# Start-up order of the parameter and first-chunk loads, the Vector engine's matching prologue, and the pacing of the weight stream

A Trainium2 kernel in raw Bass, reviewed for correctness before it was run.

## The reference

~~~python
import numpy as np
import jax
import jax.numpy as jnp
def _softmax(x, axis=-1):
    return jax.nn.softmax(x, axis=axis)
def _gelu(x):
    return jax.nn.gelu(x, approximate=True)
def _silu(x):
    return jax.nn.silu(x)
def _sigmoid(x):
    return jax.nn.sigmoid(x)
def _layernorm(x, axis=-1, eps=1e-05):
    m = jnp.mean(x, axis=axis, keepdims=True)
    v = jnp.var(x, axis=axis, keepdims=True)
    return (x - m) / jnp.sqrt(v + eps)
def _scatter_add(tgt, idx, src, axis=0):
    return tgt.at[idx].add(src)
def _segment_sum(src, seg, n):
    return jax.ops.segment_sum(src, seg, n)
kernel_name = 'mk_macaron_d1_jaxref_r4_7e7b45'
def setup_inputs(seed: int=0):
    np.random.seed(seed)
    _w = jnp.asarray
    def _L0_attn_setup():
        import jax, jax.numpy as jnp
        import numpy as np
        DT = 0.01
        DAMP_MIN = 0.0005
        BATCH, SEQ, D_IN, N_STATE = (16, 512, 256, 128)
        key = jax.random.key(seed)
        k1, k2, k3, k4, k5 = jax.random.split(key, 5)
        u = jax.random.normal(k1, (BATCH, SEQ, D_IN), jnp.float32)
        A_real = jnp.minimum(jax.random.normal(k2, (N_STATE,), jnp.float32) * 0.1 - DAMP_MIN, -DAMP_MIN)
        A_imag = jax.random.normal(k3, (N_STATE,), jnp.float32)
        B = jax.random.normal(k4, (N_STATE, D_IN), jnp.float32) * 0.02
        C = jax.random.normal(k5, (D_IN, N_STATE), jnp.float32) * 0.02
        return {'u': u, 'A_real': A_real, 'A_imag': A_imag, 'B': B, 'C': C}
    _L0_attn_in = _L0_attn_setup()
    def _L0_ffn_setup():
        import jax, jax.numpy as jnp
        import numpy as np
        B, S, D, E, F = (2, 512, 256, 8, 1024)
        key = jax.random.key(seed)
        ks = jax.random.split(key, 4)
        return {'hidden_states': jax.random.normal(ks[0], (B, S, D), dtype=jnp.float32), 'Wr': jax.random.normal(ks[1], (D, E), dtype=jnp.float32) * (1.0 / np.sqrt(D)), 'W1': jax.random.normal(ks[2], (E, D, F), dtype=jnp.float32) * (1.0 / np.sqrt(D)), 'b1': jnp.zeros((E, F), dtype=jnp.float32), 'W2': jax.random.normal(ks[3], (E, F, D), dtype=jnp.float32) * (1.0 / np.sqrt(F)), 'b2': jnp.zeros((E, D), dtype=jnp.float32)}
    _L0_ffn_in = _L0_ffn_setup()
    _d = {'L0_attn_u': _L0_attn_in['u'], 'L0_attn_A_real': _L0_attn_in['A_real'], 'L0_attn_A_imag': _L0_attn_in['A_imag'], 'L0_attn_B': _L0_attn_in['B'], 'L0_attn_C': _L0_attn_in['C'], 'L0_ffn_Wr': _L0_ffn_in['Wr'], 'L0_ffn_W1': _L0_ffn_in['W1'], 'L0_ffn_b1': _L0_ffn_in['b1'], 'L0_ffn_W2': _L0_ffn_in['W2'], 'L0_ffn_b2': _L0_ffn_in['b2']}
    _x0 = _d['L0_attn_u']
    _d['L0_attn_u'] = jax.random.normal(jax.random.fold_in(jax.random.key(seed), 1), (1, 4096, 256), dtype=_x0.dtype)
    del _x0
    return _d
def reference(L0_attn_u, L0_attn_A_real, L0_attn_A_imag, L0_attn_B, L0_attn_C, L0_ffn_Wr, L0_ffn_W1, L0_ffn_b1, L0_ffn_W2, L0_ffn_b2):
    def _L0_attn_ref(u, A_real, A_imag, B, C):
        import jax, jax.numpy as jnp
        import numpy as np
        DT = 0.01
        DAMP_MIN = 0.0005
        BATCH, SEQ, D_IN, N_STATE = (16, 512, 256, 128)
        dt = jnp.float32(DT)
        a = (A_real + 1j * A_imag).astype(jnp.complex64)
        denom = 1.0 - dt / 2 * a
        a_disc = (1.0 + dt / 2 * a) / denom
        B_disc = jnp.sqrt(dt) * B.astype(jnp.complex64) / denom[:, None]
        Bu = jnp.einsum('btd,nd->tbn', u, B_disc)
        def step(h, bu_t):
            h = a_disc * h + bu_t
            return (h, h)
        h0 = jnp.zeros((u.shape[0], a.shape[0]), jnp.complex64)
        _, hs = jax.lax.scan(step, h0, Bu)
        y = jnp.einsum('tbn,dn->btd', hs.real, C)
        return y
    def _L0_ffn_ref(hidden_states, Wr, W1, b1, W2, b2):
        import jax, jax.numpy as jnp
        import numpy as np
        B, S, D, E, F = (2, 512, 256, 8, 1024)
        b, s, d = hidden_states.shape
        e = Wr.shape[1]
        x = hidden_states.reshape(b * s, d)
        router_logits = x @ Wr
        router_probs = jax.nn.softmax(router_logits, axis=-1)
        expert_idx = jnp.argmax(router_probs, axis=-1)
        p_max = jnp.max(router_probs, axis=-1, keepdims=True)
        def expert_mlp(w1, bb1, w2, bb2):
            h = jax.nn.gelu(x @ w1 + bb1, approximate=False)
            return h @ w2 + bb2
        outs = jax.vmap(expert_mlp)(W1, b1, W2, b2)
        onehot = jax.nn.one_hot(expert_idx, e, dtype=x.dtype)
        next_states = jnp.einsum('te,etd->td', onehot, outs)
        out = p_max * next_states
        return out.reshape(b, s, d)
    x = L0_attn_u
    x = x + 0.5 * _L0_ffn_ref(_layernorm(x, axis=-1), L0_ffn_Wr, L0_ffn_W1, L0_ffn_b1, L0_ffn_W2, L0_ffn_b2)
    x = x + _L0_attn_ref(_layernorm(x, axis=-1), L0_attn_A_real, L0_attn_A_imag, L0_attn_B, L0_attn_C)
    x = x + 0.5 * _L0_ffn_ref(_layernorm(x, axis=-1), L0_ffn_Wr, L0_ffn_W1, L0_ffn_b1, L0_ffn_W2, L0_ffn_b2)
    return x
_drawn_inputs = setup_inputs
def setup_inputs(seed=0):
    import zlib
    import numpy as np
    out = dict(_drawn_inputs(seed))
    spreads = {'L0_ffn_b1': (0.0, 0.279), 'L0_ffn_b2': (0.0, 0.1)}
    factors = {}
    for name, (base, spread) in spreads.items():
        noise = np.random.default_rng([zlib.crc32(name.encode()), seed]).standard_normal(out[name].shape)
        drawn = base * np.exp(spread * noise) if base else spread * noise
        out[name] = jnp.asarray(drawn.astype(out[name].dtype))
    for name, factor in factors.items():
        out[name] = (out[name] * factor).astype(out[name].dtype)
    return out
~~~

## The kernel before

This version passed the check below.

Parts that the change does not touch are left out, as marked.

~~~python
from contextlib import ExitStack
import concourse.bass as bass
from concourse import mybir
F32 = mybir.dt.float32
F16 = mybir.dt.float16
BF16 = mybir.dt.bfloat16
I32 = mybir.dt.int32
U32 = mybir.dt.uint32
U8 = mybir.dt.uint8
ALU = mybir.AluOpType
ACT = mybir.ActivationFunctionType
AX = mybir.AxisListType.X
ABSMAX = bass.bass_isa.ReduceOp.absmax
P = 128
T = 4096
D = 256
DC = D // P
E = 8
F = 1024
FC = F // P
N = 128
NJ = T // P
CH = 512
CT = CH // P
NC = T // CH
NT = NJ + E - 1
LATE = 4
XS = 5
GR = 8
RING = 6
EPS = 1e-5
DT = 0.01
BIG = 8192.0
SX = 2.0 ** 10
TOP = 2.0 ** 14
HB = float(D)
EXPONENT = 0x7F800000
TINY = 1e-30
WE = DC * F
WB = 2 * WE * 2
LAG = 4
TURNS = NT // RING
AHEAD = 2
def hold(engine, held, sem, value):
    engine.wait_ge(sem, value)
    if not isinstance(value, int):
        engine.sem_inc(held, 1)
def tile(turn, k):
    turn, k = turn + k // RING, k % RING
    return turn * RING + k, k, turn
def over_tiles(engine, step):
    for k in range(RING):
        step(0, k)
    with engine.Fori(1, TURNS) as it:
        for k in range(RING):
            step(it, k)
    for k in range(NT - TURNS * RING):
        step(TURNS, k)
def chunk(turn, k):
    turn, k = turn + k // 2, k % 2
    return turn * 2 + k, k, turn
def before(q, end):
    return not isinstance(q, int) or q < end
def has(q, n):
    return not isinstance(q, int) or q >= n
class Chain:
    def __init__(self, engine, sem, held=None):
# ... lines 68 to 74 left out
    def over_chunks(self, step):
# ... lines 76 to 78 left out
        first = self.n - start
        with self.engine.Fori(1, NC // 2 - 1) as it:
            self.turns, self.n = it * first, start
            step(it, 0)
            step(it, 1)
            assert self.n - start == first
        self.turns, self.n = 0, start + first * (NC // 2 - 1)
        step(NC // 2 - 1, 0)
        step(NC // 2 - 1, 1)
def macaron(nc, A):
    u, out = A["L0_attn_u"][0], A["out"][0]
    x1_dram = nc.dram_tensor("x_after_ffn1", [T, D], F32, kind="Internal").ap()
    rec_dram = {ph: nc.dram_tensor(f"records_{ph}", [T, 4], F32, kind="Internal").ap() for ph in (1, 2)}
    x2_dram = nc.dram_tensor("x_after_ssm", [T, D], F32, kind="Internal").ap()
    ctx = ExitStack()
    with ctx:
        def sb(name, shape, dt=F32):
            return ctx.enter_context(nc.sbuf_tensor(name, shape, dt))
        def sem(name):
            return ctx.enter_context(nc.semaphore(name))
        ARENA = 15872
# ... lines 100 to 111 left out
        mhalf = sb("mhalf", [P, CT])
        wr = sb("wr", [P, DC, E])
        bt = sb("bt", [P, DC, N])
        ct = sb("ct", [P, D])
        b1t = sb("b1t", [P, E * FC])
        ev = sb("ev", [P, 24])
        turn = sb("turn", [P, 2, CH])
# ... lines 119 to 122 left out
        wall2 = sb("wall2", [P, 2, 2])
        b1max = sb("b1max", [P, E])
        b1all = sb("b1all", [P, E])
        wall = sb("wall", [P, 2 * E])
# ... lines 127 to 137 left out
        def view(at, *shape, dt=F32):
# ... lines 139 to 145 left out
            if len(shape) == 1:
                return a
            return a.rearrange("p (" + " ".join(names) + ") -> p " + " ".join(names),
                               **{n: s for n, s in zip(names, shape)})
        xc = [view(8192 + k * CT * D, CT, D) for k in range(2)]
        xnc = [view(10240 + k * CT * D, CT, D) for k in range(2)]
        xtc = view(12288, DC, CH)
        sval = view(8192, NJ, 2, NT, dt=BF16)
        q1 = view(9472, NJ, NT, dt=BF16)
        onerow = view(10240, NJ, P, dt=BF16)
        rt = [view(14336 + 256 * k, E * NJ) for k in range(6)]
        hb = [view(k * 1024, FC, P) for k in range(2)]
        hs = [view(2048 + k * 1024, 2, FC, P, dt=F16) for k in range(2)]
        xg = [view(4096 + k * D, D) for k in range(RING)]
        xng = [view(5632 + k * D, D) for k in range(2)]
        xts = [view(6144 + k * 256, 2, DC, P, dt=F16) for k in range(2)]
        og = [view(6656 + k * D, D) for k in range(2)]
        b2b = view(7168, E * D)
        xs = [view(k * CT * D, CT, D) for k in range(XS)]
        uns = [view(5120 + k * CT * D, CT, D) for k in range(2)]
        uts = view(7168, DC, CH)
        xn3 = [view(8192 + k * CT * D, CT, D) for k in range(2)]
        xt3 = view(10240, DC, CH)
        mod = view(11264, 2, CH)
        aa = view(12288, 2, CH)
# ... lines 171 to 183 left out
        bank = [ctx.enter_context(nc.psum_tensor(f"bank{k}", [P, 512], F32)) for k in range(8)]
        par_in = sem("par_in")
        xload = [sem(f"xload{k}") for k in range(2)]
        wload = [sem(f"wload{k}") for k in range(4)]
        iota_done = sem("iota_done")
        const_done = sem("const_done")
        par_t = sem("par_t")
        par_sb = sem("par_sb")
        dve_chain = sem("dve_chain")
        pool_chain = sem("pool_chain")
# ... lines 194 to 198 left out
        s_nb = sem("s_nb")
        s_zi = sem("s_zi")
        s_zr = sem("s_zr")
        s_ar = sem("s_ar")
        s_nb3 = sem("s_nb3")
        a_xn = sem("a_xn")
        a_t = sem("a_t")
        a_xt = sem("a_xt")
        a_lg = sem("a_lg")
        a_lgsb = sem("a_lgsb")
        w_max = sem("w_max")
        w_all = sem("w_all")
        w_sc = sem("w_sc")
        w_hi = sem("w_hi")
        w_ws = sem("w_ws")
        w_lo = sem("w_lo")
        w_lo_dve = sem("w_lo_dve")
        s_gs = sem("s_gs")
        s_mi = sem("s_mi")
        b1_max = sem("b1_max")
        b1_all = sem("b1_all")
        inv_done = sem("inv_done")
        S = {}
        for ph in (1, 2):
            S[ph] = {k: sem(f"{k}_{ph}") for k in (
                "diff exps onehot counts rec_ready rec_stored pos row rowused sorted_sb b2in gidx sidx xn turned "
                "xt_hi xt m1 gelu h_hi hsplit m2 o_chain o").split()}
            S[ph]["gath"] = [sem(f"gath{k}_{ph}") for k in range(RING)]
            S[ph]["scat"] = [sem(f"scat{k}_{ph}") for k in range(RING)]
        sx = [sem(f"s_load{k}") for k in range(XS)]
        s_store = [sem(f"s_store{k}") for k in range(XS)]
        s_stats, s_un, s_ut, s_uts, s_g, s_in, s_hr, s_y, s_x2, s_st3, s_xn3, s_t3, s_xt3, s_lg, s_lgsb = (
            sem(n) for n in ("s_stats s_un s_ut s_uts s_g s_in s_hr s_y s_x2 s_st3 s_xn3 s_t3 s_xt3 s_lg "
                             "s_lgsb").split())
        W1 = A["L0_ffn_W1"].rearrange("e (c p) f -> e p c f", p=P)
        W2 = A["L0_ffn_W2"].rearrange("e (c p) d -> e p c d", p=P)
        u_chunks = u.rearrange("(n i p) d -> n p i d", p=P, i=CT)
        x1_chunks = x1_dram.rearrange("(n i p) d -> n p i d", p=P, i=CT)
        x2_chunks = x2_dram.rearrange("(n i p) d -> n p i d", p=P, i=CT)
        ENTRY = NC // 2
        def in_slot(k):
            return len(range(k, NT, RING))
        def later(it):
            return not (isinstance(it, int) and it == 0)
        def at(q, n):
            return bass.ds(q * n, n)
        def weight_parts(e, which):
            a = big[:, bass.ds(e * (2 * WB) + which * WB, WB)].bitcast(F16)
            if which == 0:
                a = a.rearrange("p (h w) -> p h w", h=2)
            else:
                a = a.rearrange("p (f h d) -> p h f d", f=FC, h=2)
            return a[:, 0], a[:, 1]
        def pool_splits(k, which):
            return {(0, 0): 0, (1, 0): 1, (1, 1): 2}.get((k, which))
        def raw(e, which):
            a = big[:, bass.ds(e * (2 * WB) + (which + LAG) * WB, WB)].bitcast(F32)
            return a if which == 0 else a.rearrange("p (f d) -> p f d", f=FC)
        braw = view(14336, D)
        craw = view(14592, DC, N)
        b1raw = view(14848, P)[0:E * FC]
        araw = sb("araw", [P, 2])
        NPAR = 6
        block = ctx.enter_context(nc.Block())
        @block.sync
        def _(sp):
            sp.dma_start(araw[:, 0:1], A["L0_attn_A_real"].unsqueeze(1)).then_inc(par_in, 16)
            sp.dma_start(araw[:, 1:2], A["L0_attn_A_imag"].unsqueeze(1)).then_inc(par_in, 16)
            sp.dma_start(braw, A["L0_attn_B"]).then_inc(par_in, 16)
            sp.dma_start(craw, A["L0_attn_C"].rearrange("(c p) n -> p c n", p=P)).then_inc(par_in, 16)
            sp.dma_start(wr[:], A["L0_ffn_Wr"].rearrange("(c p) e -> p c e", p=P)).then_inc(par_in, 16)
            sp.dma_start(b1raw, A["L0_ffn_b1"].rearrange("e (c p) -> (e c) p", p=P)).then_inc(par_in, 16)
            def load_x(turn, k):
                c, k, turn = chunk(turn, k)
                if has(c, 2):
                    sp.wait_ge(a_xn, c - 1)
                sp.dma_start(xc[k], u_chunks[bass.ds(c, 1)].squeeze(0)).then_inc(xload[k], 16)
            def load_weights(turn, k):
                e, k, turn = chunk(turn, k)
                for which, W in enumerate((W1, W2)):
                    sp.dma_start(big[:, bass.ds(e * (2 * WB) + (which + LAG) * WB, WB)].bitcast(F32)
                                 .rearrange("p (c f) -> p c f", c=W.shape[2]),
                                 W[bass.ds(e, 1)].squeeze(0)).then_inc(wload[2 * k + which], 16)
            def entry(turn, k):
                c = chunk(turn, k)[0]
                if before(c, NC - 1):
                    load_weights(turn, k + 1)
                if before(c, NC - 2):
                    load_x(turn, k + 2)
            load_x(0, 0)
            load_weights(0, 0)
            load_x(0, 1)
            Chain(sp, None).over_chunks(entry)
            def load_b2(ph):
                sp.wait_ge(S[ph]["sorted_sb"], 1)
                if ph == 1:
                    sp.wait_ge(w_lo, 3 * E // 2)
                    sp.wait_ge(w_lo_dve, E // 2)
                sp.dma_start(b2b, A["L0_ffn_b2"].rearrange("e d -> (e d)").partition_broadcast(P)) \
                    .then_inc(S[ph]["b2in"], 16)
            def store_records(ph):
                sp.wait_ge(S[ph]["rec_ready"], 1)
                sp.dma_start(rec_dram[ph].rearrange("(p j) k -> p j k", p=P), records[:]).then_inc(S[ph]["rec_stored"], 16)
            store_records(1)
            load_b2(1)
            for k in range(RING):
                sp.wait_ge(S[1]["scat"][k], 16 * in_slot(k))
            for c in range(XS):
                sp.dma_start(xs[c], x1_chunks[c]).then_inc(sx[c], 16)
            for c in range(NC):
                sp.wait_ge(s_x2, c + 1)
                sp.dma_start(x2_chunks[c], xs[c % XS]).then_inc(s_store[c % XS], 16)
                new = c - 1 + XS
                if c >= 1 and new < NC:
                    sp.wait_ge(s_store[new % XS], 16 * (new // XS))
                    sp.wait_ge(s_xn3, c)
                    sp.dma_start(xs[new % XS], x1_chunks[new]).then_inc(sx[new % XS], 16)
            store_records(2)
            load_b2(2)
            for k in range(RING):
                sp.wait_ge(S[2]["scat"][k], 16 * in_slot(k))
        @block.gpsimd
        def _(pool):
            chain = Chain(pool, pool_chain, pool_held)
            pool.iota(iota_i[:], [[1, P]], base=0, channel_multiplier=0).then_inc(iota_done, 1)
            pool.iota(part_i[:], [[0, 1]], base=0, channel_multiplier=1).then_inc(iota_done, 1)
            pool.memset(mhalf[:], -0.5).then_inc(iota_done, 1)
            hold(pool, pool_held, iota_done, 3)
            def inv_std(slot, means, to, ready, n, done):
                hold(pool, pool_held, ready, n)
                chain.link(pool.tensor_tensor(to, ve[:, slot, :], mhalf[:], ALU.pow))
                pool.tensor_tensor(nb[:, slot, :], means, to, ALU.mult).then_inc(done, 1)
            def entry_std(turn, k):
                c, k, turn = chunk(turn, k)
                if has(c, 2):
                    hold(pool, pool_held, a_xn, c - 1)
                inv_std(k, nmean[:, at(c, CT)], rstd[:, at(c, CT)], a_stats, c + 1, a_nb)
# ... lines 336 to 344 left out
            def entry(turn, k):
                c = chunk(turn, k)[0]
                if before(c, NC - 1):
                    entry_std(turn, k + 1)
                hold(pool, pool_held, w_max, 2 * c + 2)
                pool.partition_all_reduce(wall2[:, k, :], wmax2[:, k, :], P, ABSMAX).then_inc(w_all, 1)
                if has(c, 1):
                    low_parts(turn, k - 1)
            entry_std(0, 0)
            hold(pool, pool_held, rho_in, 1)
            pool.tensor_tensor(ev[:, 13:14], ev[:, 12:13], mhalf[:, 0:1], ALU.pow).then_inc(rho_out, 1)
            chain.over_chunks(entry)
            hold(pool, pool_held, b1_max, 1)
            pool.partition_all_reduce(b1all[:], b1max[:], P, ABSMAX).then_inc(b1_all, 1)
            low_parts(NC // 2 - 1, 1)
            def ffn(ph, src, dst):
# ... lines 361 to 370 left out
                def fetch(turn, k):
                    q, k, turn = tile(turn, k)
                    if has(q, RING):
                        hold(pool, pool_held, s["o"], q - RING + 1)
                    pool.tensor_copy(gidx[:, k, :], sorti[:, at(q, 1), 0:2].squeeze(1)).then_inc(s["gidx"], 1)
# ... lines 376 to 379 left out
                def norm(turn, k):
                    q, k, turn = tile(turn, k)
                    if has(q, 2):
                        hold(pool, pool_held, s["turned"], q - 1)
                    hold(pool, pool_held, s["gath"][k], turn * 32 + 32)
# ... lines 385 to 394 left out
                def step(turn, k):
                    q = tile(turn, k)[0]
                    if has(q, AHEAD):
                        norm(turn, k - AHEAD)
                    if has(q, RING):
                        scatter(turn, k - RING)
                    fetch(turn, k)
# ... lines 402 to 429 left out
        def _(act):
# ... lines 431 to 436 left out
            def entry_rows(turn, k):
                c, k, turn = chunk(turn, k)
                if has(c, 2):
                    hold(act, act_held, a_t, c - 1)
                normalise(k, xc[k], xnc[k], lambda i: rstd[:, bass.ds(c * CT + i, 1)], a_nb, c + 1, a_xn)
            def entry(turn, k):
# ... lines 443 to 445 left out
                hold(act, act_held, a_t, c + 1)
                if has(c, 1):
                    hold(act, act_held, a_lg, c)
                for d in range(DC):
                    last = act.copy(xtc[:, d, :], bank[2 * k + d][:])
                last.then_inc(a_xt, 1)
                hold(act, act_held, w_sc, c + 1)
                for which in range(2):
# ... lines 454 to 456 left out
                    n = pool_splits(k, which)
                    if has(c, 2):
                        if n is None:
                            hold(act, act_held, w_lo_dve, turn)
                        else:
                            hold(act, act_held, w_lo, turn * 3 + n - 2)
                    act.activation(hi, src, ACT.Copy, scale=scale).then_inc(w_hi, 1)
                    if n is not None:
                        act.activation(src, src, ACT.Copy, scale=scale).then_inc(w_ws, 1)
            entry_rows(0, 0)
            Chain(act, None).over_chunks(entry)
            def ffn(ph):
# ... lines 469 to 474 left out
                def step(turn, k):
                    q, k, turn = tile(turn, k)
                    e = act.value_load(eid[0:1, at(q, 1)], min_val=0, max_val=E - 1)
                    for half in range(2):
                        act.wait_ge(s["m1"], q * 2 + half + 1)
                        if half == 0 and (not isinstance(q, int) or q >= 2):
                            act.wait_ge(s["hsplit"], q * 2 - 2)
                        for f in range(half * 4, half * 4 + 4):
                            src = bank[2 * (k % 2) + half][:, (f % 4) * P:(f % 4 + 1) * P]
                            last = act.activation(hb[k % 2][:, f, :], src, ACT.Gelu,
                                                  bias=b1t[:, bass.ds(e * FC + f, 1)], scale=inv1[:, bass.ds(e, 1)])
                        last.then_inc(s["gelu"], 1)
                over_tiles(act, step)
            ffn(1)
            act.activation(spare[:], mhalf[:, 0:1], ACT.Exp)
            for c in range(-2, NC + 2):
                if 0 <= c + 1 < NC:
                    act.wait_ge(s_ut, c + 2)
                    if c >= 0:
                        act.wait_ge(s_g, c + 1)
                    for d in range(DC):
                        last = act.copy(uts[:, d, :], bank[d][:])
                    last.then_inc(s_uts, 1)
                if c >= 2:
                    d3 = c - 2
                    if d3 >= 2:
                        act.wait_ge(s_t3, d3 - 1)
                    normalise(2 + d3 % 2, xs[d3 % XS], xn3[d3 % 2], lambda i: rstd[:, d3 * CT + i:d3 * CT + i + 1],
                              s_nb3, d3 + 1, s_xn3)
                if 0 <= c + 1 < NC:
                    act.wait_ge(s_g, c + 2)
                    if c >= 0:
                        act.wait_ge(s_mi, c + 1)
                        act.wait_ge(s_in, c + 1)
                    act.copy(gs, bank[4][:]).then_inc(s_gs, 1)
                if c >= 2:
                    act.wait_ge(s_t3, d3 + 1)
                    if d3 >= 1:
                        act.wait_ge(s_lg, d3)
                    for d in range(DC):
                        last = act.copy(xt3[:, d, :], bank[2 + d][:])
                    last.then_inc(s_xt3, 1)
                for n in {-2: (0, 1), -1: ()}.get(c, (c + 2,) if c + 2 < NC else ()):
                    if n >= 2:
                        act.wait_ge(s_ut, n - 1)
                    normalise(n % 2, xs[n % XS], uns[n % 2], lambda i: rs[:, n % 2, i:i + 1], s_nb, n + 1, s_un)
            ffn(2)
        @block.vector
        def _(dve):
            chain = Chain(dve, dve_chain, dve_held)
            link = chain.link
            dve.wait_ge(iota_done, 2)
            dve.tensor_copy(iota_r[:], iota_i[:])
            link(dve.tensor_copy(part[:], part_i[:]))
            dve.tensor_scalar(ident[:], iota_r[:], part[:], None, ALU.is_equal).then_inc(const_done, 1)
            dve.tensor_scalar(earlier[:], iota_r[:], part[:], None, ALU.is_gt)
            dve.memset(ones[:], 1.0)
            dve.memset(one[:], 1.0)
            dve.tensor_scalar(rev[:], iota_r[:, 0:E], -1.0, float(E), ALU.mult, ALU.add)
            dve.tensor_scalar(tile_start[:], iota_r[:, 0:NJ], float(P), -BIG, ALU.mult, ALU.add)
            dve.tensor_copy(iota_b[:], iota_r[:])
            dve.memset(records[:, :, 3], 0.0)
            dve.wait_ge(par_t, 1)
            dve.tensor_copy(bt[:], bank[4][:, 0:DC * N].rearrange("p (c n) -> p c n", c=DC))
            dve.tensor_copy(ct[:], bank[4][:, DC * N:DC * N + D]).then_inc(par_sb, 1)
            link(dve.tensor_copy(b1t[:], bank[5][:, 0:E * FC]))
            dve.tensor_reduce(b1max[:], b1t[:].rearrange("p (e c) -> p e c", c=FC), AX, ALU.max,
                              apply_absolute_value=True).then_inc(b1_max, 1)
            def row_stats(src, k, means, done):
                for i in range(CT):
                    last = dve.bn_stats(stats[:, k, i, :], src[:, i, :])
                link(last)
                for i in range(CT):
                    last = dve.bn_aggr(mv[:, k, i, :], stats[:, k, i, :])
                link(last)
                dve.tensor_scalar(means, mv[:, k, :, 0], -1.0, None, ALU.mult)
                dve.tensor_scalar(ve[:, k, :], mv[:, k, :, 1], EPS, None, ALU.add).then_inc(done, 1)
            def entry_stats(turn, k):
                c, k, turn = chunk(turn, k)
                dve.wait_ge(xload[k], turn * 16 + 16)
                if has(c, 2):
                    dve.wait_ge(a_nb, c - 1)
                row_stats(xc[k], k, nmean[:, at(c, CT)], a_stats)
            def entry_logits(turn, k):
                c, k, turn = chunk(turn, k)
                dve.wait_ge(a_lg, c + 1)
                dve.tensor_copy(logits[:, at(c, CT), :],
                                bank[6 + k][:, 0:CT * E].rearrange("p (i e) -> p i e", e=E)).then_inc(a_lgsb, 1)
            def entry(turn, k):
                c = chunk(turn, k)[0]
                if before(c, NC - 1):
                    entry_stats(turn, k + 1)
                for which in range(2):
                    dve.wait_ge(wload[2 * k + which], turn * 16 + 16)
                    dve.tensor_reduce(wmax2[:, k, which:which + 1],
                                      big[:, bass.ds(c * (2 * WB) + (which + LAG) * WB, WB)].bitcast(F32),
                                      AX, ALU.max, apply_absolute_value=True).then_inc(w_max, 1)
                if has(c, 1):
                    entry_logits(turn, k - 1)
                if k == 1:
                    hi, lo = weight_parts(c - 1, 1)
                    dve.wait_ge(w_hi, 2 * c)
                    dve.scalar_tensor_tensor(lo, raw(c - 1, 1), wscale[:, bass.ds(c * 2 - 1, 1)], hi,
                                             ALU.mult, ALU.subtract).then_inc(w_lo_dve, 1)
                two = at(c, 2)
                dve.wait_ge(w_all, c + 1)
                link(dve.tensor_scalar(wall[:, two], wall2[:, k, :], TINY, None, ALU.max))
                link(dve.tensor_scalar(wpow[:, two].bitcast(I32), wall[:, two].bitcast(I32), EXPONENT, None,
                                       ALU.bitwise_and))
                link(dve.reciprocal(wscale[:, two], wpow[:, two]))
                dve.tensor_scalar(wscale[:, two], wscale[:, two], TOP, None, ALU.mult).then_inc(w_sc, 1)
            entry_stats(0, 0)
            col = lambda k: ev[:, k:k + 1]
            link(dve.tensor_scalar(ev[:, 0:2], araw[:], DT / 2, None, ALU.mult))
            dve.tensor_scalar(col(2), col(0), -1.0, 1.0, ALU.mult, ALU.add)
            dve.tensor_scalar(col(3), col(0), 1.0, None, ALU.add)
            link(dve.tensor_tensor(col(4), col(1), col(1), ALU.mult))
            dve.scalar_tensor_tensor(col(5), col(2), col(2), col(4), ALU.mult, ALU.add)
            link(dve.scalar_tensor_tensor(col(6), col(3), col(2), col(4), ALU.mult, ALU.subtract))
            dve.reciprocal(col(7), col(5))
            link(dve.tensor_tensor(col(8), col(2), col(3), ALU.add))
            link(dve.tensor_tensor(col(9), col(8), col(1), ALU.mult))
            dve.tensor_tensor(col(10), col(6), col(7), ALU.mult)
            link(dve.tensor_tensor(col(11), col(9), col(7), ALU.mult))
            dve.tensor_scalar(col(14), col(2), col(7), DT ** 0.5, ALU.mult, ALU.mult)
            dve.tensor_scalar(col(15), col(1), col(7), DT ** 0.5, ALU.mult, ALU.mult)
            link(dve.tensor_tensor(col(16), col(10), col(10), ALU.mult))
            dve.scalar_tensor_tensor(col(12), col(11), col(11), col(16), ALU.mult, ALU.add).then_inc(rho_in, 1)
            dve.wait_ge(rho_in, 1)
            dve.wait_ge(rho_out, 1)
            dve.tensor_tensor(rho[:], col(12), col(13), ALU.mult)
            dve.tensor_scalar(turn[:, 0, 0:1], col(10), col(13), None, ALU.mult)
            link(dve.tensor_scalar(turn[:, 1, 0:1], col(11), col(13), None, ALU.mult))
            chain.over_chunks(entry)
            entry_logits(NC // 2 - 1, 1)
            dve.wait_ge(a_lgsb, NC)
            def double(n):
                c0, s0 = turn[:, 0, 0:n], turn[:, 1, 0:n]
                cn, sn = turn[:, 0, n - 1:n], turn[:, 1, n - 1:n]
                dve.tensor_scalar(back[:, 0, 0:n], s0, sn, None, ALU.mult)
                link(dve.tensor_scalar(back[:, 1, 0:n], c0, sn, None, ALU.mult))
                dve.scalar_tensor_tensor(turn[:, 0, n:2 * n], c0, cn, back[:, 0, 0:n], ALU.mult, ALU.subtract)
                link(dve.scalar_tensor_tensor(turn[:, 1, n:2 * n], s0, cn, back[:, 1, 0:n], ALU.mult, ALU.add))
            def readout(part):
                col_a, col_b, how = (0, 1, ALU.subtract) if part == 0 else (1, 0, ALU.add)
                tmp = aa[:, part, :]
                link(dve.tensor_scalar(tmp, turn[:, col_b, :], col(15), None, ALU.mult))
                link(dve.scalar_tensor_tensor(back[:, part, :], turn[:, col_a, :], col(14), tmp, ALU.mult, how))
            def product_scales():
                dve.wait_ge(b1_all, 1)
                w2x = lambda t, k: t[:, 0:2 * E].rearrange("p (e k) -> p k e", k=2)[:, k, :]
                link(dve.scalar_tensor_tensor(hpow[:], w2x(wall, 0), HB, b1all[:], ALU.mult, ALU.add))
                link(dve.tensor_scalar(hpow[:].bitcast(I32), hpow[:].bitcast(I32), EXPONENT, None, ALU.bitwise_and))
                link(dve.reciprocal(hscale[:], hpow[:]))
                dve.tensor_scalar(hscale[:], hscale[:], TOP, None, ALU.mult)
# ... lines 630 to 633 left out
            def route(ph):
# ... lines 635 to 637 left out
                swap = lambda a: a.rearrange("p (e j) -> p j e", e=E)
                over_e = lambda a: a.unsqueeze(2).to_broadcast([P, NJ, E])
                top = rt[5][:, 0:NJ]
                first = rt[5][:, NJ:2 * NJ]
# ... lines 642 to 644 left out
                small = lambda k: rt[5][:, 5 * NJ + 8 * k:5 * NJ + 8 * k + 8]
                link(dve.tensor_reduce(top, logits[:], AX, ALU.max))
                link(dve.tensor_tensor(je(rt[2]), logits[:], over_e(top), ALU.is_equal))
                link(dve.tensor_tensor(je(rt[2]), je(rt[2]), rev[:].unsqueeze(1).to_broadcast([P, NJ, E]), ALU.mult))
                link(dve.tensor_reduce(first, je(rt[2]), AX, ALU.max))
                onehot = rt[3][:, 0:E * NJ // 2].bitcast(BF16)
                dve.tensor_tensor(swap(onehot), rev[:].unsqueeze(1).to_broadcast([P, NJ, E]), over_e(first),
                                  ALU.is_equal).then_inc(s["onehot"], 1)
                dve.tensor_tensor(je(rt[0]), logits[:], over_e(top), ALU.subtract).then_inc(s["diff"], 1)
                if ph == 1:
                    product_scales()
                dve.wait_ge(s["exps"], 1)
                link(dve.tensor_reduce(halfp, je(rt[1]), AX, ALU.add))
                link(dve.reciprocal(halfp, halfp))
                dve.tensor_scalar(halfp, halfp, 0.5, None, ALU.mult).then_inc(s["rec_ready"], 1)
# ... lines 660 to 674 left out
                link(dve.tensor_tensor(rt[2], rt[2], bank[5][:, 0:256], ALU.add))
                link(dve.tensor_tensor(ej(rt[2]), ej(rt[2]), shift.unsqueeze(2).to_broadcast([P, E, NJ]), ALU.add))
                link(dve.tensor_tensor(rt[2], rt[2], onehot, ALU.mult))
                link(dve.tensor_reduce(pos, swap(rt[2]), AX, ALU.add))
                posi = tile.bitcast(I32)
                link(dve.tensor_copy(posi, pos))
# ... lines 681 to 686 left out
                link(dve.tensor_copy(tile_b, tli))
                link(dve.tensor_tensor(q1, iota_b[:, 0:NT].unsqueeze(1).to_broadcast([P, NJ, NT]),
                                       tile_b.unsqueeze(2).to_broadcast([P, NJ, NT]), ALU.is_equal))
                dve.tensor_tensor(sval[:, :, 0, :], q1, tile_start[:].unsqueeze(2).to_broadcast([P, NJ, NT]), ALU.mult)
                dve.tensor_scalar(sval[:, :, 1, :], q1, part[:], None, ALU.mult).then_inc(s["pos"], 1)
                for g in range(NJ // GR):
                    rows = slice(GR * g, GR * g + GR)
                    dve.tensor_tensor(onerow[:, rows, :], iota_b[:].unsqueeze(1).to_broadcast([P, GR, P]),
                                      slot_b[:, rows].unsqueeze(2).to_broadcast([P, GR, P]),
                                      ALU.is_equal).then_inc(s["row"], 1)
                ntc = view(12288, NT, E)
                link(dve.tensor_tensor(ntc, iota_r[:, 0:NT].unsqueeze(2).to_broadcast([P, NT, E]),
                                       tend.unsqueeze(1).to_broadcast([P, NT, E]), ALU.is_ge))
                eidf = view(12800, NT)
                link(dve.tensor_reduce(eidf, ntc, AX, ALU.add))
                dve.tensor_scalar(eid[:], eidf, float(E - 1), None, ALU.min)
                dve.wait_ge(s["rowused"], NJ // GR)
# ... lines 704 to 711 left out
            def ffn(ph):
# ... lines 713 to 718 left out
                def expert(q):
                    return dve.value_load(eid[0:1, at(q, 1)], min_val=0, max_val=E - 1)
                def split_x(turn, k):
                    q, k, turn = tile(turn, k)
                    dve.wait_ge(s["turned"], q + 1)
                    if has(q, 2):
                        dve.wait_ge(s["m1"], q * 2 - 2)
                    src = bank[6 + k % 2][:, 0:DC * P].rearrange("p (c t) -> p c t", c=DC)
                    dve.tensor_scalar(xts[k % 2][:, 0], src, SX, None, ALU.mult).then_inc(s["xt_hi"], 1)
                    dve.wait_ge(s["xt_hi"], q + 1)
                    dve.scalar_tensor_tensor(xts[k % 2][:, 1], src, SX, xts[k % 2][:, 0], ALU.mult, ALU.subtract) \
                        .then_inc(s["xt"], 1)
                def split_h(turn, k):
                    q, k, turn = tile(turn, k)
                    e = expert(q)
                    if has(q, 2):
                        dve.wait_ge(s["m2"], q - 1)
                    for half in range(2):
# ... lines 737 to 744 left out
                def result(turn, k):
# ... lines 746 to 748 left out
                    dve.wait_ge(s["m2"], q + 1)
                    if has(q, 2):
                        dve.wait_ge(s["scat"][before_k], before_turn * 16 + 16)
                    o, acc = og[k % 2], bank[4 + k % 2]
# ... lines 753 to 759 left out
                def step(turn, k):
                    q = tile(turn, k)[0]
                    if not isinstance(q, int) or q + 2 < NT:
                        split_x(turn, k + 2)
                    if not isinstance(q, int) or q + 1 < NT:
                        split_h(turn, k + 1)
                    result(turn, k)
# ... lines 767 to 828 left out
        def _(pe):
            pe.wait_ge(const_done, 1)
            pe.wait_ge(par_in, 16 * NPAR)
            for c in range(DC):
                pe.transpose(bank[4][:, c * N:(c + 1) * N], braw[:, c * P:(c + 1) * P], ident[:])
                pe.transpose(bank[4][:, DC * N + c * P:DC * N + (c + 1) * P], craw[:, c, :], ident[:])
            pe.transpose(bank[5][:, 0:E * FC], b1raw, ident[0:E * FC, 0:E * FC]).then_inc(par_t, 1)
            def turn_rows(src, banks, done):
                for d in range(DC):
                    for i in range(CT):
                        last = pe.transpose(banks[d][:, i * P:(i + 1) * P], src[:, i, d * P:(d + 1) * P], ident[:])
                last.then_inc(done, 1)
            def route_logits(src, dst, done):
                for i in range(CT):
                    for d in range(DC):
                        last = pe.matmul(dst[:, i * E:(i + 1) * E], src[:, d, i * P:(i + 1) * P], wr[:, d, :],
                                         start=(d == 0), stop=(d == DC - 1))
                last.then_inc(done, 1)
            def entry(turn, k):
                c = chunk(turn, k)[0]
                pe.wait_ge(a_xn, c + 1)
                if has(c, 2):
                    pe.wait_ge(a_xt, c - 1)
                turn_rows(xnc[k], bank[2 * k:2 * k + 2], a_t)
                pe.wait_ge(a_xt, c + 1)
                if has(c, 2):
                    pe.wait_ge(a_lgsb, c - 1)
                route_logits(xtc, bank[6 + k][:, 0:CT * E], a_lg)
            Chain(pe, None).over_chunks(entry)
            def route(ph):
                s = S[ph]
                onehot = rt[3][:, 0:E * NJ // 2].bitcast(BF16)
                pe.wait_ge(s["onehot"], 1)
                pe.matmul(bank[5][:, 0:256], earlier[:], onehot, start=True, stop=True)
                pe.matmul(bank[5][:, 256:512], ones[:], onehot, start=True, stop=True).then_inc(s["counts"], 1)
                pe.wait_ge(s["pos"], 1)
                for g in range(NJ // GR):
# ... lines 866 to 974 left out
INPUTS = ("L0_attn_u L0_attn_A_real L0_attn_A_imag L0_attn_B L0_attn_C L0_ffn_Wr L0_ffn_W1 L0_ffn_b1 L0_ffn_W2 "
          "L0_ffn_b2").split()
def kernel(**inputs):
# ... lines 978 to 982 left out
    aps = {name: nc.dram_tensor(name, a.shape, F32, kind="ExternalInput").ap() for name, a in arrays.items()}
    aps["out"] = nc.dram_tensor("out", (1, T, D), F32, kind="ExternalOutput").ap()
# ... lines 985 to 987 left out
~~~

## The change

The first activation chunk is now loaded ahead of the six small parameter loads, and the second chunk ahead of the first expert's weights, so row statistics can begin as soon as the data lands. On the Vector engine, the copies of the transposed parameters move behind the statistics of chunk 0, so that engine no longer idles waiting for the transposes. Weight loads from expert 2 onward wait until the weights two experts earlier have been scanned for their maximum, which leaves at most one load pending per `wload` semaphore. An unused helper is removed.

~~~diff
--- before.py
+++ after.py
@@ -237,10 +237,8 @@
         x2_chunks = x2_dram.rearrange("(n i p) d -> n p i d", p=P, i=CT)
         ENTRY = NC // 2
         def in_slot(k):
             return len(range(k, NT, RING))
-        def later(it):
-            return not (isinstance(it, int) and it == 0)
         def at(q, n):
             return bass.ds(q * n, n)
         def weight_parts(e, which):
             a = big[:, bass.ds(e * (2 * WB) + which * WB, WB)].bitcast(F16)
@@ -261,21 +259,17 @@
         NPAR = 6
         block = ctx.enter_context(nc.Block())
         @block.sync
         def _(sp):
-            sp.dma_start(araw[:, 0:1], A["L0_attn_A_real"].unsqueeze(1)).then_inc(par_in, 16)
-            sp.dma_start(araw[:, 1:2], A["L0_attn_A_imag"].unsqueeze(1)).then_inc(par_in, 16)
-            sp.dma_start(braw, A["L0_attn_B"]).then_inc(par_in, 16)
-            sp.dma_start(craw, A["L0_attn_C"].rearrange("(c p) n -> p c n", p=P)).then_inc(par_in, 16)
-            sp.dma_start(wr[:], A["L0_ffn_Wr"].rearrange("(c p) e -> p c e", p=P)).then_inc(par_in, 16)
-            sp.dma_start(b1raw, A["L0_ffn_b1"].rearrange("e (c p) -> (e c) p", p=P)).then_inc(par_in, 16)
             def load_x(turn, k):
                 c, k, turn = chunk(turn, k)
                 if has(c, 2):
                     sp.wait_ge(a_xn, c - 1)
                 sp.dma_start(xc[k], u_chunks[bass.ds(c, 1)].squeeze(0)).then_inc(xload[k], 16)
             def load_weights(turn, k):
                 e, k, turn = chunk(turn, k)
+                if has(e, 2):
+                    sp.wait_ge(w_max, 2 * e - 2)
                 for which, W in enumerate((W1, W2)):
                     sp.dma_start(big[:, bass.ds(e * (2 * WB) + (which + LAG) * WB, WB)].bitcast(F32)
                                  .rearrange("p (c f) -> p c f", c=W.shape[2]),
                                  W[bass.ds(e, 1)].squeeze(0)).then_inc(wload[2 * k + which], 16)
@@ -285,10 +279,16 @@
                     load_weights(turn, k + 1)
                 if before(c, NC - 2):
                     load_x(turn, k + 2)
             load_x(0, 0)
+            sp.dma_start(araw[:, 0:1], A["L0_attn_A_real"].unsqueeze(1)).then_inc(par_in, 16)
+            sp.dma_start(araw[:, 1:2], A["L0_attn_A_imag"].unsqueeze(1)).then_inc(par_in, 16)
+            sp.dma_start(braw, A["L0_attn_B"]).then_inc(par_in, 16)
+            sp.dma_start(craw, A["L0_attn_C"].rearrange("(c p) n -> p c n", p=P)).then_inc(par_in, 16)
+            sp.dma_start(wr[:], A["L0_ffn_Wr"].rearrange("(c p) e -> p c e", p=P)).then_inc(par_in, 16)
+            sp.dma_start(b1raw, A["L0_ffn_b1"].rearrange("e (c p) -> (e c) p", p=P)).then_inc(par_in, 16)
+            load_x(0, 1)
             load_weights(0, 0)
-            load_x(0, 1)
             Chain(sp, None).over_chunks(entry)
             def load_b2(ph):
                 sp.wait_ge(S[ph]["sorted_sb"], 1)
                 if ph == 1:
@@ -533,14 +533,8 @@
             dve.tensor_scalar(rev[:], iota_r[:, 0:E], -1.0, float(E), ALU.mult, ALU.add)
             dve.tensor_scalar(tile_start[:], iota_r[:, 0:NJ], float(P), -BIG, ALU.mult, ALU.add)
             dve.tensor_copy(iota_b[:], iota_r[:])
             dve.memset(records[:, :, 3], 0.0)
-            dve.wait_ge(par_t, 1)
-            dve.tensor_copy(bt[:], bank[4][:, 0:DC * N].rearrange("p (c n) -> p c n", c=DC))
-            dve.tensor_copy(ct[:], bank[4][:, DC * N:DC * N + D]).then_inc(par_sb, 1)
-            link(dve.tensor_copy(b1t[:], bank[5][:, 0:E * FC]))
-            dve.tensor_reduce(b1max[:], b1t[:].rearrange("p (e c) -> p e c", c=FC), AX, ALU.max,
-                              apply_absolute_value=True).then_inc(b1_max, 1)
             def row_stats(src, k, means, done):
                 for i in range(CT):
                     last = dve.bn_stats(stats[:, k, i, :], src[:, i, :])
                 link(last)
@@ -583,8 +577,14 @@
                                        ALU.bitwise_and))
                 link(dve.reciprocal(wscale[:, two], wpow[:, two]))
                 dve.tensor_scalar(wscale[:, two], wscale[:, two], TOP, None, ALU.mult).then_inc(w_sc, 1)
             entry_stats(0, 0)
+            dve.wait_ge(par_t, 1)
+            dve.tensor_copy(bt[:], bank[4][:, 0:DC * N].rearrange("p (c n) -> p c n", c=DC))
+            dve.tensor_copy(ct[:], bank[4][:, DC * N:DC * N + D]).then_inc(par_sb, 1)
+            link(dve.tensor_copy(b1t[:], bank[5][:, 0:E * FC]))
+            dve.tensor_reduce(b1max[:], b1t[:].rearrange("p (e c) -> p e c", c=FC), AX, ALU.max,
+                              apply_absolute_value=True).then_inc(b1_max, 1)
             col = lambda k: ev[:, k:k + 1]
             link(dve.tensor_scalar(ev[:, 0:2], araw[:], DT / 2, None, ALU.mult))
             dve.tensor_scalar(col(2), col(0), -1.0, 1.0, ALU.mult, ALU.add)
             dve.tensor_scalar(col(3), col(0), 1.0, None, ALU.add)
~~~

## The check

The check is the build for the chip, then a run in the instruction-level simulator with its race detector on. The run must end, and the outputs must be finite and agree with the reference within bounds. The ways it can end:

A. it passes
B. a data race: two accesses to the same memory (SBUF, PSUM or DRAM) that nothing orders, a PSUM bank conflict among them
C. a semaphore race: a wait that different increments can meet, or an increment or clear that is not ordered with a wait and can change what the wait sees
D. deadlock or hang: instructions wait on each other for ever, whether the build finds the cycle, the simulator stops, or the run times out
E. NaN or inf turns up in an output or on the way
F. wrong values: finite, but they differ from the reference by more than the check allows
G. a read of memory that was never written or still holds another tile's data, or an access out of bounds
H. the build refuses the kernel: no space, an operand or instruction that the hardware rules do not allow, or a check of the builder such as low-precision accumulation
I. the chip stops the program with an error

## The review, before the run

**New wait on the sync queue (riskiest).** `sp.wait_ge(w_max, 2 * e - 2)` stands before a queue that also feeds `xc`, so a cycle is the first suspicion.
- Vector `entry(c)` raises `w_max` twice, so the value `2e-2` means entries 0 to e-2 have finished both reductions.
- Sync `entry(c)` issues weights c+1, so it waits for `w_max >= 2c`, which is the reductions in Vector `entry(c-1)`.
- Those reductions need x chunk c (through `entry_stats(c)`), weights c-1, and `a_nb >= c-1`.
- Chunk c and weights c-1 were both issued by sync `entry(c-2)` or the prologue.
- Vector `entry(c-2)` needs `w_all >= c-1` and the logits of chunk c-3. Pool raises `w_all` before `low_parts`. The logits need only work on chunks and weights already loaded.
- Nothing in the chain needs x chunk c+2 or weights c+1, which are still unissued.

Trip by trip, e=0 and e=1 do not wait. The waits for e=2 to e=7 are 2, 4, 6, 8, 10 and 12. `Fori(1, 3)` covers c=2..5, where the expression gives 4·it and 4·it+2. The tail issues e=7 at 12 and no e=8. The final count is 16, so every wait can be met.

**Semaphores.** `wload[2*k+which]` is shared by experts e and e-2. The Vector engine waits for e-2's full count before its reduction, and the new wait follows that reduction, so two increments of one semaphore no longer overlap. This is the hazard that the Trainium skill's "DMA: Bandwidth & Descriptors" describes for two DMAs in flight on one semaphore. `par_in` still gets 6 × 16 against `16 * NPAR`. Only the Vector engine, in order, increments `w_max`.

**x buffers.** Chunks 0 and 1 go to different `xc` buffers and different `xload` semaphores. Chunk 2 into `xc[0]` still waits for `a_xn >= 1`, which follows both the statistics and the normalise reads.

**Weight buffers.** Each raw load goes to its own slot, at `which + LAG`. The later overwrite of that slot by a split is still held by `w_lo` or `w_lo_dve`, which are unchanged.

**Moved Vector code.** `entry_stats(0, 0)` needs only `xload[0]`, not a parameter, so it cannot block on `par_t`. PE raises `par_t` after `const_done` and `par_in`, and neither depends on chunk 0. `araw` is still read after `par_t`, hence after all six parameter loads. The `b1t` copy keeps its `link` before the reduction into `b1max`. The Trainium skill's "VectorE: DVE Perf Modes" says program order alone does not make that read safe. The links are renumbered in trace order, and the number before `over_chunks` is unchanged.

**PSUM.** The Vector engine may now read banks 4 and 5 while PE starts chunk 0. `turn_rows` writes banks 0–3 and `route_logits` writes banks 6–7, so they never meet. The next visible write to bank 5 waits for `onehot`, which the Vector engine raises much later.

**Arena.** `braw`, `craw` and `b1raw` start at 14336, above `xc`, `xnc` and `xtc`, which end at 13312. `rt` reuses that space only in routing, after the transposes.

**Pool and Scalar.** `entry_std(0, 0)` gets `a_stats` earlier. `rho_in` follows on the same Vector stream, so there is no inversion.

**Numerics, shapes, build.** No arithmetic or shape changes. Register-valued waits of this form already exist on the sync queue (`a_xn, c - 1`), and `2 * c` is used elsewhere.

The removed `later` has no use in the lines shown. A hidden use would raise an error at build.

The place that deserves the least trust is the `w_max` wait inside `load_weights`, since it stalls the queue that also carries x. The dependency count above closes it.

A 93%, B 2%, C 1%, D 2%, E 0.3%, F 0.4%, G 0.3%, H 0.9%, I 0.1%

Forecast: A

## The result

The version passed the check.

## An earlier try

An earlier version of this change failed with a semaphore race:

~~~text
SemaphoreRace: DVE (I-4242) waits for semaphore $103 wload0 >= 16, which can be met by SP (I-60) (incremented it to 16) and also by SP (I-66) (incremented it to 32): on hardware the wait may pass after either.
~~~

From that version to this one:

~~~diff
--- before.py
+++ after.py
@@ -261,18 +261,20 @@
         @block.sync
         def _(sp):
             def load_x(turn, k):
                 c, k, turn = chunk(turn, k)
                 if has(c, 2):
                     sp.wait_ge(a_xn, c - 1)
                 sp.dma_start(xc[k], u_chunks[bass.ds(c, 1)].squeeze(0)).then_inc(xload[k], 16)
             def load_weights(turn, k):
                 e, k, turn = chunk(turn, k)
+                if has(e, 2):
+                    sp.wait_ge(w_max, 2 * e - 2)
                 for which, W in enumerate((W1, W2)):
                     sp.dma_start(big[:, bass.ds(e * (2 * WB) + (which + LAG) * WB, WB)].bitcast(F32)
                                  .rearrange("p (c f) -> p c f", c=W.shape[2]),
                                  W[bass.ds(e, 1)].squeeze(0)).then_inc(wload[2 * k + which], 16)
             def entry(turn, k):
                 c = chunk(turn, k)[0]
                 if before(c, NC - 1):
                     load_weights(turn, k + 1)
                 if before(c, NC - 2):
~~~

## Which parts matter

Each of these was run through the same check:

- the change without its part at lines 265 to 270 (from `sp.dma_start(araw[:, 0:1], A["L0_attn_A_real"].unsqueeze(1)).then_inc(`) of the kernel before: failed with a data race ("RaceCondition: Single-core race (core 0) / WRITE(araw) without proper synchronization with prior op WRITE(araw) that updates par_in to 16, but this WRITE only waited on par_in >= 0. Both are SDMA packets (numbered per (queue, engine) ring, over the whole run, in the order their producers registered them): prior is packets on HWDGE queue of SP (qSPDynamicHW) engines 0,1,2,3,4,5,6,7,8,9,10,11,12,13,14,15 (#0 on engine 0); current is packets on HWDGE queue of SP (qSPDynamicHW) engines 0,1,2,3,4,5,6,7,8,9,10,11,12,13,14,15 (#7 on engine 0): same ring (engine")
- the change without its part at lines 289 to 290 (from `load_weights(0, 0)`) of the kernel before: deadlocked ("DeadlockException: Deadlock detected! / simulate(): machine quiescent with 71 timeline(s) still parked — deadlock: /   core 0 I-1389: parked on SemWait { wait: SyncWait { sync_type: semaphore, id: 119, ant_name: Some("a_nb"), wait_mode: sem_ge_imm, wait_value: Some(2), wait_reg: None }, receive_overhead_ns: 8 }")
- the change without its part at lines 537 to 542 (from `dve.wait_ge(par_t, 1)`) of the kernel before: passed the check

## Why

**The semaphore race is closed by one wait.** The earlier try differs from this version only in lacking `if has(e, 2):` and `sp.wait_ge(w_max, 2 * e - 2)`. It failed: "DVE (I-4242) waits for semaphore $103 wload0 >= 16, which can be met by SP (I-60) (incremented it to 16) and also by SP (I-66) (incremented it to 32)". `wload[2 * k + which]` at index 0 serves W1 of the even experts. The count 16 therefore belongs to expert 0 and 32 to expert 2.

In this version expert 2 waits for `w_max >= 2`. In the lines shown, `w_max` is raised only by the Vector engine's two reductions per entry, each behind its own `dve.wait_ge(wload[2 * k + which], turn * 16 + 16)`. Both of entry 0's `wload` waits have therefore passed before expert 2's load is issued. In general, `2e-2` covers entries 0 to e-2, and e-2 is the previous user of the same semaphores. With `2 * e - 4`, expert 2 would wait for 0 and the earlier failure should return (not run).

**Why the old order passed without that wait.** No run isolates this, but the code suggests a reason. Vector entry 0 runs `entry_stats` for chunk 1, which waits for `xload[1]`, before it waits for `wload[0]`. The old prologue issued `load_weights(0, 0)` before `load_x(0, 1)` on the same queue, so chunk 1's arrival could vouch for the weights. In the loop, sync `entry(c)` still issues weights c+1 before x chunk c+2, so later trips keep that order. The swap removes it for expert 0 alone, and the reported wait is that one. Whether the detector credits ring order in this way is not shown.

**The new wait does not deadlock.** Sync `entry(c)` asks for `w_max >= 2c`, which is the reductions of Vector entry c-1. Those need weights c-1 and x chunk c, both issued by sync entry c-2 or the prologue. The awaited values for experts 2 to 7 are 2, 4, 6, 8, 10 and 12, and the total is 16. A value of `2 * e + 2` would ask for the reductions of the very weights still to be issued, and would hang (not run).

**The parameter loads occur exactly once, before PE needs them.** PE waits for `par_in` at `16 * NPAR`, which is 96, and six loads give 96.
- With the part at lines 265 to 270 left out, the old copies stay beside the new ones. The result was a race between two `WRITE(araw)`, the second being #7 on its ring: six parameter loads and one x load precede it.
- With the part at lines 289 to 290 left out, the run deadlocked. The likely reading is that no parameter load remains.

On that reading, PE stops at `par_in`, ahead of its transposes and `par_t`. The Vector engine finishes `entry_stats(0, 0)` and stops at the moved `par_t` wait, ahead of `rho_in` and its loop. Pool finishes `entry_std(0, 0)`, taking `a_nb` to 1, and stops at `rho_in`, ahead of its loop. The reported wait for `a_nb` 2 fits Scalar's normalise of chunk 1, although the message names no engine.

**The Vector move does not appear to be load-bearing.** The run without the part at lines 537 to 542 passed. By analogy with lines 265 to 270, it probably held both copies of the block, the first in its old place. If so, the change also passes with a `par_t` wait in the old place; the block in its old place alone was not run with the new load order. No timing is shown, so the gain is unmeasured.

**PSUM.** The deferred reads of banks 4 and 5 can now overlap PE's chunk-0 work. `turn_rows` uses banks 0 to 3 and `route_logits` uses banks 6 and 7.

## On a chip

The pass does not show DMA completion timing on silicon. The Trainium skill's "DMA: Bandwidth & Descriptors" says that two DMAs in flight on one semaphore can fill each other's count; by the code, the `w_max` wait keeps two weight loads from overlapping on one `wload` semaphore. Nothing shown measures whether the new order is faster on a chip.

## The review in hindsight

The forecast was right. The deciding step was "The Vector engine waits for e-2's full count before its reduction, and the new wait follows that reduction, so two increments of one semaphore no longer overlap." The earlier try, which lacks this wait, confirms that an order of this kind is needed.

Two points were thin. The review did not ask why the kernel before passed without the wait. Comparing `load_weights(0, 0)` and `load_x(0, 1)` in both prologues with the Vector order, `xload[1]` and then `wload[0]`, would have suggested that the swap is what makes the wait necessary.

The deadlock argument lists what "Vector `entry(c-2)` needs" but omits `dve.wait_ge(w_hi, 2 * c)`, which odd entries also pass. It is harmless: in entry c it asks for the Scalar splits of chunks 0 to c-1, whose weights were issued earlier and already scanned.

## What to carry to other kernels

When loads on one queue are reordered, list every semaphore that more than one load increments, even where each load has its own buffer, and check that the consumer's wait, or the landing of the loads it counts, is ordered before any load on that semaphore that it does not count is issued, or that an earlier wait of the consumer already vouches for the counted loads, as chunk 1's arrival may have done before the swap. An order that a neighbouring load happened to supply can vanish with the swap, as the earlier try suggests. Give the later load an explicit wait on the consumer's progress, then count that its value needs only loads already issued. When a block of loads moves, confirm that exactly one copy remains: the left-out runs gave a race in one case and a deadlock in the other.
